# A change to a kernel

A Trainium2 kernel in raw Bass. Each change is traced through the code before it is run; then its result is given, and at the end why.

## The inputs

From the reference program:

~~~python
kernel_name = 'mk_decoder_preln_d1_seqx_r4_2dd530'
~~~

The reference program's inputs, by name, type and shape:

~~~text
x: float32 [16, 128, 512]
ctx_1024: float32 [16, 128, 256]
L0_attn_Wq: float32 [256, 512]
L0_attn_Wk: float32 [256, 512]
L0_attn_Wkg1: float32 [16, 512]
L0_attn_Wkg2: float32 [256, 16]
L0_attn_bkg2: float32 [256]
L0_attn_Wv: float32 [512, 512]
L0_attn_Wg: float32 [512, 512]
L0_attn_bg: float32 [512]
L0_attn_Wo: float32 [512, 512]
L0_xattn_Wq: float32 [512, 512]
L0_xattn_bq: float32 [512]
L0_xattn_Wk: float32 [256, 512]
L0_xattn_bk: float32 [512]
L0_xattn_Wv: float32 [256, 512]
L0_xattn_bv: float32 [512]
L0_xattn_Wkv_dca: float32 [256, 1024]
L0_xattn_bkv_dca: float32 [1024]
L0_xattn_qn_w: float32 [32]
L0_xattn_qn_b: float32 [32]
L0_xattn_kn_w: float32 [32]
L0_xattn_kn_b: float32 [32]
L0_xattn_kn_dca_w: float32 [32]
L0_xattn_kn_dca_b: float32 [32]
L0_xattn_Wo: float32 [512, 512]
L0_xattn_bo: float32 [512]
L0_ffn_Wg: float32 [512, 4]
L0_ffn_bg: float32 [4]
L0_ffn_W1: float32 [4, 512, 2048]
L0_ffn_W2: float32 [4, 2048, 512]
~~~

## The kernel

This version passes the check below. Parts that the changes do not touch are left out, as marked.

~~~python
from contextlib import ExitStack
import concourse.bass as bass
from concourse import mybir
ALU = mybir.AluOpType
ACT = mybir.ActivationFunctionType
AX = mybir.AxisListType
F32 = mybir.dt.float32
F16 = mybir.dt.float16
I32 = mybir.dt.int32
U16 = mybir.dt.uint16
def decoder_layer(nc, stage_out, x, ctx_t, dca_t, w_attn, w_ctx, w_kg2, b_kg2, b_g, b_q, b_kv, b_dca,
                  cols_n, b_o, w_gate, b_gate, w1, w2, out):
    B, L, D = x.shape
    P = 128
    KC = D // P
# ... lines 16 to 49 left out
    with ExitStack() as ctx:
# ... lines 51 to 57 left out
        ident = keep("ident", [P, P])
# ... lines 59 to 84 left out
        head_cols = sb("head_cols", [P, 6])
# ... lines 86 to 140 left out
        qraw = sb("qraw", [P, D])
        qsq = sb("qsq", [P, HEADS, DV + 1])
        qT = sb("qT", [P, KC, L])
# ... lines 144 to 166 left out
        dca32 = flat(qT).rearrange("p (k n) -> p k n", k=CC)
        dca_h = flat(ch).rearrange("p (k n) -> p k n", k=CC)
        dca_l = flat(cl).rearrange("p (k n) -> p k n", k=CC)
        dca_o = [qraw[:, :], flat(pT[2]), flat(kT), vx[1][:, :]]
# ... lines 171 to 253 left out
        psum_all = ctx.enter_context(nc.psum_tensor("ps", [P, 4 * 1024], F32))
# ... lines 255 to 258 left out
        c0, c1 = psum[3][:, 0:512], psum[3][:, 512:1024]
        SCORE_PS = (b1, b0, a0, d0)
        CROSS_PS = (b0, d1, c0, c1)
# ... lines 262 to 288 left out
        qn_r, qT_ps, qT_r = map(sem, ("qn_r", "qT_ps", "qT_r"))
# ... lines 290 to 318 left out
        def after(eng, signal, b, nth=1, per=1, ago=0):
            if not isinstance(b, int) or b >= ago:
                eng.wait_ge(signal, per * (b - ago) + nth)
        def first(b, n):
            return isinstance(b, int) and b == n
        def turn_bank(n):
            return b1 if n >= 5 and n % 2 else a0
        def on(stage, step, *args):
            if stage:
                step(stage, *args)
        def reload_group(b):
            return [g for g, bs in enumerate(RELOADS) if b in bs][0]
        def pipeline(eng, body, drain, first={}):
            def fixed(t):
                return [(t - k, (t - k) % 2, (t - k) // 2) if 0 <= t - k < B else None for k in range(LAGS)]
            for t in range(LAGS):
                if t in first:
                    first[t]()
# ... lines 337 to 351 left out
        CENTRED = {4: 2 * KC + 2, 5: 2 * KC + 4, "kv bias": 2 * KC + 6, 6: 2 * KC + 8, "q bias": 2 * KC + 10}
# ... lines 353 to 368 left out
        consts_b = [(bq_sb[:, :], b_q.partition_broadcast(BROW)), (bo_sb[:, :], b_o.partition_broadcast(P)),
                    (bkv_sb[0:KEYS, :], b_kv.partition_broadcast(KEYS)), (bkv_sb[KEYS:P, :], b_dca.partition_broadcast(NDCA)),
                    (head_cols[:, :], cols_n), *[(wgate_sb[:, k, 0:E], w_gate[:, k * P:(k + 1) * P].rearrange("e p -> p e")) for k in range(KC)],
# ... lines 372 to 400 left out
        def _(sp):
# ... lines 402 to 414 left out
            with nc.allow_non_contiguous_dma(reason="the bias of the decay as a row"):
# ... lines 416 to 531 left out
        def _(pool):
            pool.memset(ident[:, :], 0.0).then_inc(pool_const, 1)
# ... lines 534 to 547 left out
            pool.affine_select(out=ident[:, :], in_=ident[:, :], compare_op=ALU.not_equal, fill=1.0, base=0,
# ... lines 549 to 555 left out
            def deviation(s, n):
                b, par, half = s
                after(pool, stat[n], b, nth=3, per=3)
                pool.tensor_tensor(vare[n][:, :], aggr[n][:, 1:2], eps_row[:, n:n + 1], ALU.add).then_inc(dev[n], 1)
# ... lines 560 to 563 left out
                if n == 0 and first(b, 1):
# ... lines 565 to 575 left out
            def k_decay(s):
# ... lines 577 to 585 left out
                if first(b, 0):
                    centre(4)
                if first(b, 1):
# ... lines 589 to 598 left out
            def k_bias(s):
# ... lines 600 to 602 left out
                if first(b, 0):
                    pool.wait_ge(cent, CENTRED["kv bias"])
                pool.tensor_tensor(kraw[:, :], kraw[:, :], bkv_sb[:, 0:D], ALU.add).then_inc(kb_r, 1)
            def v_bias(s):
# ... lines 607 to 609 left out
                pool.tensor_tensor(vx[par][:, :], vx[par][:, :], bkv_sb[:, D:2 * D], ALU.add).then_inc(vb_r, 1)
            def out_bias(s):
                b, par, half = s
                after(pool, xn2_r, b)
                pool.tensor_tensor(x_all[:, seq(b)], x_all[:, seq(b)], bo_sb[:, :], ALU.add).then_inc(xbo_r, 1)
# ... lines 615 to 730 left out
        def _(act):
            def split_hi(n):
# ... lines 733 to 737 left out
                for src, hi, lo in split_parts(n):
                    last = act.activation(hi, src, ACT.Copy, scale=WS)
                last.then_inc(stage_hi, 1)
            def weights_attention():
                act.wait_ge(consts_a1_in, 16 * len(consts_a1))
                act.activation(wkg1h[:, :, 0:DK], KG_STAGE, ACT.Copy, scale=WS).then_inc(stage_hi, 1)
            def second_hi():
                act.wait_ge(dca_in, 16)
                act.activation(dca_h, dca32, ACT.Copy, scale=XS).then_inc(dca_split, 1)
                split_hi(4)
            def second_out():
                for t in range(4):
                    act.wait_ge(dca_ps, t + 1)
                    act.activation(dca_o[t], psum[2 + t // 2][:, (t % 2) * 512:(t % 2 + 1) * 512], ACT.Copy, scale=UN).then_inc(dca_out, 1)
# ... lines 752 to 754 left out
            def take(dst, ps, scale, done):
                act.activation(dst, ps, ACT.Copy, scale=scale).then_inc(done, 1)
            def cols(ps):
                return ps.rearrange("p (k n) -> p k n", k=KC)
            def x_hi(s):
                after(act, xt_ps, s[0])
                take(xth[:, :, :], cols(a0), XS, xth_r)
                if first(s[0], 0):
                    split_hi(0)
            def kg1_out(s):
                after(act, kg1_ps, s[0])
                if first(s[0], 0):
                    act.wait_ge(pool_const, 5)
                act.activation(kg1[:, :], a1[:, 0:L], ACT.Identity, scale=UN, bias=kg_one[:, :]).then_inc(kg1_r, 1)
                if first(s[0], 0):
                    split_hi(1)
            def log_sigmoid(s):
                b, par, half = s
                after(act, kg2_ps, b)
                act.activation(zl[:, :], a0[:, 0:QK], ACT.Abs).then_inc(lsig, 1)
                after(act, lsig, b, nth=1, per=3)
                act.activation(zl[:, :], zl[:, :], ACT.Exp, scale=-1.0).then_inc(lsig, 1)
                after(act, lsig, b, nth=2, per=3)
                act.activation(zl[:, :], zl[:, :], ACT.Ln, bias=1.0).then_inc(lsig, 1)
                if first(b, 0):
                    split_hi(2)
            def q_decay(s):
                after(act, sums, s[0], nth=3, per=3)
                act.activation(eq[:, :], dq[:, :], ACT.Exp, scale=1.0 / NORM).then_inc(eq_r, 1)
                if first(s[0], 1):
                    second_out()
            def k_decay(s):
                after(act, dk_r, s[0])
                act.activation(dk[:, :, :], dk[:, :, :], ACT.Exp, scale=1.0 / NORM).then_inc(dke_r, 1)
                if first(s[0], 0):
                    split_hi(3)
                if first(s[0], 1):
                    split_hi(6)
            def v_out(s):
                b, par, half = s
                after(act, v_ps, b)
                take(v[par][:, :], a1, UN, v_r)
            def gate_sigmoid(s):
                b, par, half = s
                after(act, gf_r, b, nth=2, per=2)
                act.activation(ge[:, :], ge[:, :], ACT.Exp, scale=-1.0).then_inc(ge_r, 1)
                after(act, ge_r, b, nth=1, per=3)
                act.activation(ge[:, :], ge[:, :], ACT.Ln, bias=1.0).then_inc(ge_r, 1)
                after(act, ge_r, b, nth=2, per=3)
                act.activation(ge[:, :], ge[:, :], ACT.Exp, scale=-1.0).then_inc(ge_r, 1)
                if first(b, 0):
                    split_hi(5)
            def ramp_hi(s):
                if first(s[0], 0):
                    second_hi()
            def row_norm(s, n, dst, done):
                b, par, half = s
                after(act, dev[n], b, nth=3, per=3)
                if n == 2:
                    after(act, x3_st, b, nth=16, per=16, ago=1)
                act.activation(act_pad[:, n:n + 1], rstd[n][:, :], ACT.Copy)
                act.activation(dst[:, :], x_all[:, seq(b)], ACT.Identity, scale=rstd[n][:, :], bias=shift_row[n][:, :]).then_inc(done, 1)
            def o_out(s):
                after(act, oT_ps, s[0])
                take(oT[:, :, :], cols(b0), 1.0, oT_r)
            def o_square(s):
                square(osq[:, :, 1:DV + 1], heads(b1), o_ps, s[0], hq[0])
            def o_hi(s):
                after(act, ot_ps, s[0])
                take(oth[:, :, :], cols(b0), XS, oth_r)
            def ctx_hi(s):
                b, par, half = s
                after(act, ctx_in[par], half, nth=16, per=16)
                after(act, kv_ps, b, nth=2, per=2, ago=1)
                act.activation(cth[:, :, :], ctx32[par][:, :, :], ACT.Copy, scale=XS).then_inc(cth_r, 1)
            def kv_out(s):
                b, par, half = s
                after(act, kv_ps, b, nth=1, per=2)
                take(kraw[0:KEYS, :], c0[0:KEYS], UN, kv_ev)
                after(act, kv_ps, b, nth=2, per=2)
                take(vx[par][0:KEYS, :], c1[0:KEYS], UN, kv_ev)
            def k_square(s):
                square(ksq[:, :, 0:DV], heads(kraw[:, :]), kb_r, s[0], hq[1])
            def k_out(s):
                after(act, kT_ps, s[0])
                act.activation(kT[:, :, 0:KEYS], cols(c0)[:, :, 0:KEYS], ACT.Identity, scale=head_cols[:, 2:3], bias=head_cols[:, 3:4])
                act.activation(kT[:, :, KEYS:L], cols(c0)[:, :, KEYS:L], ACT.Identity, scale=head_cols[:, 4:5], bias=head_cols[:, 5:6]).then_inc(kT_r, 1)
            def x2_hi(s):
                after(act, x2_ps, s[0])
                take(x2h[:, :, :], cols(c0), XS, x2h_r)
                if first(s[0], 0):
                    split_hi(7)
            def q_square(s):
                b, par, half = s
                if isinstance(b, int) and b == 0:
                    act.wait_ge(dca_stored, 64)
                after(act, q_ps, b)
# ... lines 852 to 858 stand in the diff
                half_p = pr[par][:, rnd * 1024:(rnd + 1) * 1024]
                act.activation(half_p, half_p, ACT.Exp, scale=XSCALE).then_inc(exp_r[rnd], 1)
            def p_out(s, r):
                after(act, pT_ps, s[0], nth=r + 1, per=4)
                take(pT[r][:, :, :], cols(d0 if r % 2 else d1), 1.0, pT_r)
            def c_hi(s):
                after(act, pv_ps, s[0])
                take(ch[:, :, :], cols(d1), XS, ch_r)
            def rows_out(n):
                act.wait_ge(x3_ps, n + 1)
                if n >= 2:
                    act.wait_ge(part_ps, n - 1)
                elif n == 1:
                    act.wait_ge(qk_r, B)
                take(rows_T[n % 2], turn_bank(n), 1.0, x3T_r)
            def parts_out(n):
                act.wait_ge(part_ps, n + 1)
                take(lgT[:, :], a1[:, 0:L], 1.0, part_r)
            def body(s):
                on(s[2], k_square)
                on(s[1], ramp_hi)
                on(s[0], row_norm, 0, xn, xn_r)
                on(s[2], q_square)
                on(s[3], p_out, 0)
                on(s[3], p_out, 1)
                on(s[0], x_hi)
                on(s[1], o_out)
                on(s[3], p_out, 2)
                on(s[3], p_out, 3)
                on(s[2], k_out)
# ... lines 889 to 894 stand in the diff
                on(s[0], v_out)
                on(s[0], q_decay)
                on(s[1], o_hi)
                on(s[0], k_decay)
                on(s[3], row_norm, 2, xn3, xn3_r)
                on(s[2], exponents, 1)
                on(s[1], kv_out)
                on(s[1], row_norm, 1, xn2, xn2_r)
                on(s[0], ctx_hi)
                on(s[1], x2_hi)
            def head_deviation(s, n):
                after(act, hv[n], s[0])
                act.activation(hln[n][:, :], hvar[n][:, :], ACT.Ln, bias=0.0).then_inc(hdev[n], 1)
                after(act, hdev[n], s[0], nth=1, per=2)
                act.activation(hrs[n][:, :], hln[n][:, :], ACT.Exp, scale=-0.5).then_inc(hdev[n], 1)
            def drain(p, q, r):
                k_square(q)
                head_deviation(q, 1)
                q_square(q)
                p_out(p, 0)
                head_deviation(q, 2)
                p_out(p, 1)
                o_out(r)
                rows_out(0)
                p_out(p, 2)
                k_out(q)
                p_out(p, 3)
                parts_out(0)
                q_out(q)
                rows_out(1)
                c_hi(p)
                o_square(r)
                head_deviation(r, 0)
                gate_sigmoid(r)
                parts_out(1)
                rows_out(2)
                parts_out(2)
                rows_out(3)
                o_hi(r)
                exponents(q, 0)
                exponents(q, 1)
                parts_out(3)
                kv_out(r)
                row_norm(r, 1, xn2, xn2_r)
                rows_out(4)
                x2_hi(r)
                k_square(r)
                rows_out(5)
                head_deviation(r, 1)
                parts_out(4)
                row_norm(p, 2, xn3, xn3_r)
                q_square(r)
                parts_out(5)
                rows_out(6)
                head_deviation(r, 2)
                k_out(r)
                rows_out(7)
                parts_out(6)
                p_out(q, 0)
                p_out(q, 1)
                q_out(r)
                parts_out(7)
                rows_out(8)
                p_out(q, 2)
                p_out(q, 3)
                c_hi(q)
                exponents(r, 0)
                parts_out(8)
                rows_out(9)
                exponents(r, 1)
                parts_out(9)
                rows_out(10)
                rows_out(11)
                parts_out(10)
                parts_out(11)
                rows_out(12)
                p_out(r, 0)
                p_out(r, 1)
                p_out(r, 2)
                p_out(r, 3)
# ... lines 975 to 988 left out
            def split_piece(e, n):
                _, dst, _, k = w_piece(e, n)
                act.wait_ge(*loaded(e, n))
                act.activation(dst, staging(e, n).rearrange("p (k n) -> p k n", k=k), ACT.Copy, scale=WS).then_inc(w_hi, 1)
            def tokens_hi(e):
                for t in range(4):
                    act.wait_ge(xgT_ps, 4 * e + (t + 1))
                    act.activation(xgh[:, :, t * P:(t + 1) * P], cols(psum[t % 2][:, 0:512]),
                                   ACT.Copy, scale=XS).then_inc(xgh_r, 1)
            def gelu(e, f):
# ... lines 999 to 1002 left out
                act.activation(hg[f % NH], H_PS[f % NH], ACT.Gelu, scale=UN).then_inc(hg_r, 1)
# ... lines 1004 to 1024 left out
        def _(pe):
            def mm3(o, lh, ll, rh, rl, first, last):
                nc.tensor.matmul(o, lh, rh, start=first, stop=False)
                nc.tensor.matmul(o, lh, rl, start=False, stop=False)
                return nc.tensor.matmul(o, ll, rh, start=False, stop=last)
            def turn(ps, src, done):
                for c in range(KC):
                    last = nc.tensor.transpose(ps[:, c * P:(c + 1) * P], src[:, c * P:(c + 1) * P], ident[:, :])
                last.then_inc(done, 1)
            def rows(ps, xh, xl, col, done, opens=True, ks=range(KC)):
                for k in ks:
                    last = mm3(ps, xh[:, k, :], xl[:, k, :], wh[:, k, col:col + D], wl[:, k, col:col + D], opens and k == 0, k == KC - 1)
                if k == KC - 1:
                    last.then_inc(done, 1)
            def second_kv():
                pe.wait_ge(stage_lo, LOWS.index(4) + 2)
                pe.wait_ge(dca_split, 2)
                for t in range(4):
                    ps = psum[2 + t // 2][:, (t % 2) * 512:(t % 2 + 1) * 512]
                    tok = slice((t // 2) * P, (t // 2 + 1) * P)
                    col = slice((t % 2) * D, (t % 2 + 1) * D)
                    for k in range(CC):
                        last = mm3(ps, dca_h[:, k, tok], dca_l[:, k, tok], dca_w[0][k][:, col], dca_w[1][k][:, col], k == 0, k == CC - 1)
# ... lines 1048 to 1051 left out
            def warm(n):
                unit = ident[:, :].bitcast(F16)[:, 0:P]
                for i in range(n):
                    nc.tensor.matmul(c1, unit, unit.unsqueeze(1).to_broadcast([P, 4, P]), start=True, stop=True)
            def a1_turn(s):
# ... lines 1057 to 1061 left out
                turn(a0, xn[:, :], xt_ps)
                if first(b, 0):
                    warm(10)
            def a1_kg1(s):
# ... lines 1066 to 1074 left out
                if first(b, 0):
# ... lines 1076 to 1086 left out
            def a1_kg2(s):
# ... lines 1088 to 1093 left out
                last.then_inc(kg2_ps, 1)
                if first(b, 0):
                    warm(5)
            def a1_v(s):
                b, par, half = s
                weights(b, 0)
                rows(a1, xth, xtl, C_V, v_ps)
                if first(b, 1):
                    second_kv()
            def a1_g(s, ks):
                b, par, half = s
                weights(b, 2)
                after(pe, v_r, b)
                rows(a1, xth, xtl, C_G, g_ps, ks=ks)
            def a2_scores(s):
                b, par, half = s
                after(pe, qk_r, b)
                for c in range(2):
                    for i in reversed(range(NBLK)):
                        for r in range(4):
                            rw = slice(32 * r, 32 * r + 32)
                            w = max(KTW[i], 3 * BLK)
                            o = SCORE_PS[r][0:w, c * 256:(c + 1) * 256].rearrange("p (e t) -> p e t", e=2)[:, :, i * BLK:(i + 1) * BLK]
                            last = nc.tensor.matmul(o, kt[par][rw, c, KTO[i]:KTO[i] + w],
                                                    qeo[par][rw, c * NBLK + i, :, :], start=True, stop=True)
                last.then_inc(sc_ps, 1)
            def a2_o(s):
                b, par, half = s
                after(pe, scm_r, b, nth=MASKS, per=MASKS)
                after(pe, v_r, b)
                sc = scm[:, :].rearrange("p (r c e t) -> p r c e t", r=4, c=2, e=2)
                for h in range(HEADS):
                    j, e = h // 2, h % 2
                    n, c = h % 4, h // 4
                    last = nc.tensor.matmul(b0[n * DV:(n + 1) * DV, c * L:(c + 1) * L], v[par][:, h * DV:(h + 1) * DV],
                                            sc[:, j % 4, j // 4, e, :], start=True, stop=True)
                last.then_inc(oT_ps, 1)
            def a2_o_turn(s):
                after(pe, oT_r, s[0])
                turn(b1, oT[:, :, :].rearrange("p k n -> p (k n)"), o_ps)
            def a2_turn(s):
                after(pe, og_r, s[0])
                if not first(s[0], B - 1):
                    after(pe, shift, s[0], nth=2, per=4, ago=1)
                turn(b0, od[:, :], ot_ps)
            def a2_wo(s):
                b, par, half = s
                weights(b, 3)
                after(pe, otl_r, b)
                rows(b1, oth, otl, C_O, wo_ps)
            def b1_kv(s):
                b, par, half = s
                weights(b, 5)
                if isinstance(b, int) and b == 0:
                    pe.wait_ge(dca_out, 4)
                after(pe, ctl_r, b)
                after(pe, shift, b, nth=4, per=4, ago=1)
                for n, ps in enumerate((c0, c1)):
                    col = slice(n * D, (n + 1) * D)
                    for k in range(CC):
                        last = mm3(ps[0:KEYS, :], cth[:, k, :], ctl[:, k, :], wch[:, k, col], wcl[:, k, col], k == 0, k == CC - 1)
                    last.then_inc(kv_ps, 1)
            def b1_x(s):
                b, par, half = s
                after(pe, xn2_r, b)
                after(pe, kv_ev, b, nth=1, per=2)
                turn(c0, xn2[:, :], x2_ps)
            def b1_q(s):
                b, par, half = s
                weights(b, 6)
                after(pe, kv_ev, b, nth=2, per=2)
                if isinstance(b, int) and b == 0:
                    pe.wait_ge(bq_r, 2)
                nc.tensor.matmul(c1, row_w[:, :], bq16[:, :], start=True, stop=False)
                after(pe, x2l_r, b)
                rows(c1, x2h, x2l, C_XQ, q_ps, False)
            def b1_kT(s):
                after(pe, kn_r, s[0])
                turn(c0, kraw[:, :], kT_ps)
            def b1_qT(s):
# ... lines 1174 to 1183 stand in the diff
                        rw = slice(32 * r, 32 * r + 32)
                        last = nc.tensor.matmul(CROSS_PS[r][:, c * P:c * P + L], qT[rw, c, :], kT[rw, c, :], start=True, stop=True)
                last.then_inc(xs_ps, 1)
            def b1_scores_round(s, rnd):
                b, par, half = s
# ... lines 1189 to 1195 stand in the diff
                        last = nc.tensor.matmul((c0, c1)[r % 2][:, c * P:c * P + L], qT[rw, c, :], kT[rw, c, :], start=True, stop=True)
                last.then_inc(xs_ps, 1)
            def b2_turn(s, r):
                b, par, half = s
                after(pe, pr_r[r // 2], b)
                if r >= 2:
                    after(pe, pT_r, b, nth=r - 1, per=4)
                elif r == 1:
                    after(pe, x2_r, b, ago=1)
                    if not isinstance(b, int) or b + 2 < B:
                        after(pe, scm_r, b, nth=D0_MASK, per=MASKS, ago=-2)
                else:
                    after(pe, cl_r, b, ago=1)
                ps = d0 if r % 2 else d1
                pg = pr[par][:, :].rearrange("p (m n) -> p m n", n=L)
                for i in range(4):
                    rr, c = 2 * (r // 2) + i % 2, 2 * (r % 2) + i // 2
                    last = nc.tensor.transpose(ps[:, i * L:(i + 1) * L], pg[:, rr * KC + c, :], ident[:, :])
                last.then_inc(pT_ps, 1)
            def b2_pv(s):
                b, par, half = s
                after(pe, pT_r, b, nth=4, per=4)
                after(pe, vb_r, b)
                for h in range(HEADS):
                    c, rr = h // 4, h % 4
                    last = nc.tensor.matmul(d1[32 * rr:32 * rr + 32, c * L:(c + 1) * L], vx[par][:, h * DV:(h + 1) * DV],
                                            pT[2 * (rr // 2) + c // 2][:, 2 * (c % 2) + rr % 2, :], start=True, stop=True)
                last.then_inc(pv_ps, 1)
            def b2_wo(s):
                b, par, half = s
                weights(b, 7)
                after(pe, cl_r, b)
                rows(d0, ch, cl, C_XO, xo_ps)
            def row_turn(n):
                b = ROUTED[n]
                if b < EARLY:
                    g = reload_group(b)
                    pe.wait_ge(x_in[g], 16 * (1 + len(RELOADS[g])))
                else:
                    pe.wait_ge(xn3_r, b + 1)
                if n == 0:
                    pe.wait_ge(scm_r, MASKS * (B - 1) + A0_MASK)
                elif turn_bank(n) is b1 and n == 5:
                    pe.wait_ge(x1_r, B)
                else:
                    pe.wait_ge(x3T_r, n if n < 5 else n - 1)
                turn(turn_bank(n), ring[b % RING] if b < EARLY else xn3[:, :], x3_ps)
            def row_parts(n):
                if n == 0:
                    pe.wait_ge(consts_b_in, 16 * len(consts_b))
                    pe.wait_ge(gf_r, 2 * (B - 1) + 1)
                pe.wait_ge(x3T_r, n + 1)
                x3 = rows_T[n % 2].rearrange("p (k n) -> p k n", k=KC)
                for k in range(KC):
                    last = nc.tensor.matmul(a1[32 * k:32 * k + 32, 0:L], wgate_sb[:, k, :], x3[:, k, :], start=True, stop=True)
                last.then_inc(part_ps, 1)
            def row_logits(n):
                b = ROUTED[n]
                if n == 0:
                    pe.wait_ge(pool_const, 7 + KC)
                pe.wait_ge(part_r, n + 1)
                nc.tensor.matmul(LOGITS[:, b * E:(b + 1) * E], lgT[:, :], sum_e[:, :], start=True, stop=True).then_inc(lg_ps, 1)
            def body(s):
                on(s[1], a2_scores)
                on(s[2], b1_q)
                on(s[3], b2_turn, 0)
                on(s[3], b2_turn, 1)
                on(s[0], a1_turn)
                on(s[1], a2_o)
                on(s[3], b2_turn, 2)
                on(s[3], b2_turn, 3)
                on(s[2], b1_kT)
                on(s[3], b2_pv)
                on(s[0], a1_kg1)
                on(s[1], a2_o_turn)
                on(s[2], b1_qT)
                on(s[0], a1_kg2)
                on(s[2], b1_scores)
                on(s[3], b2_wo)
                on(s[0], a1_v)
# ... lines 1276 to 1278 left out
                if s[1] and first(s[1][0], 0):
# ... lines 1280 to 1285 left out
            def keep_busy(ps, n):
                for i in range(n):
                    nc.tensor.matmul(ps, same_e[:, :, :].rearrange("p e r -> p (e r)"),
# ... lines 1289 to 1408 left out
            def token_turn(e, t):
                if not (isinstance(e, int) and e == 0 and t < 2):
                    pe.wait_ge(xgl_r, 4 * e + (t - 1))
                turn(psum[t % 2][:, 0:512], xg32[:, t, :], xgT_ps)
# ... lines 1413 to 1477 left out
            keep_busy(c1, 26)
            for t in range(4):
                pe.wait_ge(xg_in[t], 16)
                token_turn(0, t)
                keep_busy(c1, 3)
# ... lines 1483 to 1487 left out
        def _(dve):
# ... lines 1489 to 1499 left out
            dve.tensor_scalar(pair_half[:, 0:1], half_id[:, :], -UN / DK, UN, ALU.mult, ALU.add).then_inc(dve_const, 1)
# ... lines 1501 to 1503 left out
            def low(dst, src, scale, hi):
                return dve.scalar_tensor_tensor(dst, src, scale, hi, ALU.mult, ALU.subtract)
            def centre_heads(ap, sums_ap, n):
                dve.tensor_reduce(sums_ap, ap, AX.X, ALU.add).then_inc(cent, 1)
                dve.wait_ge(cent, 2 * n - 1)
                return dve.scalar_tensor_tensor(ap, sums_ap.unsqueeze(len(sums_ap.shape)).to_broadcast(list(sums_ap.shape) + [DV]),
                                                -1.0 / DV, ap, ALU.mult, ALU.add).then_inc(cent, 1)
# ... lines 1511 to 1514 left out
            def means(n):
                dve.wait_ge(stage_in[n % NSTAGE], 16 * (n // NSTAGE + 1))
                for i in range(pieces[n][3]):
                    last = dve.tensor_reduce(cent_mean(n, i), heads(staged(n)[:, i, 0:D]), AX.X, ALU.add)
# ... lines 1519 to 1521 left out
            def split_low(n):
                dve.wait_ge(stage_hi, n + 2)
                for src, hi, lo in split_parts(n):
                    last = low(lo, src, WS, hi)
                last.then_inc(stage_lo, 1)
# ... lines 1527 to 1534 left out
            def bias_kv():
                dve.wait_ge(consts_b_in, 16 * len(consts_b))
                centre_heads(heads(bkv_sb[:, 0:D]), cent_sums[:, 1, :], CENTRED["kv bias"] // 2)
            def bias_q():
                centre_heads(heads(bq_sb[:, :]), cent_sums[0:BROW, 0, :], CENTRED["q bias"] // 2)
                dve.wait_ge(cent, CENTRED["q bias"])
# ... lines 1541 to 1545 left out
            def cols(ps):
                return ps.rearrange("p (k n) -> p k n", k=KC)
# ... lines 1548 to 1558 left out
            def head_var(s, n, sq):
                after(dve, hq[n], s[0])
                dve.tensor_reduce(hvar[n][:, :], sq[:, :, :], AX.X, ALU.add).then_inc(hv[n], 1)
            def head_norm(s, n, dst, src, done, scale=1.0):
                after(dve, hdev[n], s[0], nth=2, per=2)
                dve.scalar_tensor_tensor(heads(dst[:, :]), heads(src), DV ** 0.5 * scale, per_head(hrs[n][:, :]), ALU.mult, ALU.mult).then_inc(done, 1)
            def a1_stats(s):
                b, par, half = s
                if isinstance(b, int):
                    for n in x_loaded(b):
                        dve.wait_ge(x_in[n], 16)
                row_stats(0, x_all[:, seq(b)], b)
                if first(b, 1):
                    second_low()
                if first(b, 0):
                    centre_first()
            def a1_low(s):
                after(dve, xth_r, s[0])
                low(xtl[:, :, :], cols(a0), XS, xth[:, :, :]).then_inc(xtl_r, 1)
                if first(s[0], 0):
                    split_low(0)
                if first(s[0], 1):
                    means(5)
            def a1_weights(s):
                if first(s[0], 0):
                    split_low(1)
            def a1_sums(s):
                b, par, half = s
                after(dve, lsig, b, nth=3, per=3)
                dve.scalar_tensor_tensor(lsg[:, :], a0[:, 0:QK], 0.0, zl[:, :], ALU.min, ALU.subtract).then_inc(sums, 1)
                after(dve, sums, b, nth=1, per=3)
                dve.tensor_tensor_scan(G[:, :], carry[:, :], lsg[:, :], 0.0, ALU.mult, ALU.add).then_inc(sums, 1)
                after(dve, sums, b, nth=2, per=3)
                G3 = G[:, :].rearrange("p (n t) -> p n t", t=BLK)
                m = BLK // 2 - 1
                dve.tensor_tensor(dq[:, :].rearrange("p (n t) -> p n t", t=BLK), G3,
                                  G3[:, :, m:m + 1].to_broadcast([P, 2 * NBLK, BLK]), ALU.subtract).then_inc(sums, 1)
                if first(b, 0):
                    split_low(2)
                    means(4)
                if first(b, 1):
                    means(6)
            def a1_decayed(s):
                b, par, half = s
                after(dve, qk_ps, b)
                after(dve, eq_r, b)
                blocks = lambda ap: ap.rearrange("p (n t) -> p n t", t=BLK)
                for e in range(2):
                    dve.scalar_tensor_tensor(qeo[par][:, :, e, :], blocks(a0[:, 0:QK]), pair_half[:, e:e + 1], blocks(eq[:, :]),
                                             ALU.mult, ALU.mult)
                after(dve, dke_r, b)
                k3 = a0[:, QK:2 * QK].rearrange("p (c t) -> p c t", c=2)
                for i in range(NBLK):
                    w = slice(KTO[i], KTO[i] + KTW[i])
                    last = dve.scalar_tensor_tensor(kt[par][:, :, w], k3[:, :, 0:KTW[i]], GLA_SCALE * UN, dk[:, :, w],
                                                    ALU.mult, ALU.mult)
                last.then_inc(qk_r, 1)
                if first(b, 1):
                    split_low(6)
            def a1_gate(s):
                after(dve, g_ps, s[0])
                dve.scalar_tensor_tensor(gf[:, :], a1, UN, bg_sb[:, :], ALU.mult, ALU.add).then_inc(gf_r, 1)
            def a1_gate_floor(s):
                after(dve, gf_r, s[0], nth=1, per=2)
                dve.tensor_scalar(ge[:, :], gf[:, :], GATE_FLOOR, None, ALU.max).then_inc(gf_r, 1)
                if first(s[0], 0):
                    bias_kv()
            def a2_mask(s, part):
                if part == D0_MASK:
                    wait_apart(sc_ps, s[0] + 1)
                groups = lambda ap: ap.rearrange("p (g t) -> p g t", t=2 * L)
                src, lo, n = {D0_MASK: (d0, 1536, 2), A0_MASK: (a0, 1024, 2), MASKS: (psum[1][:, :], 0, 4)}[part]
                mask = causal[:, :, :].bitcast(I32).rearrange("p e t -> p (e t)").unsqueeze(1).to_broadcast([P, n, 2 * L])
                dve.copy_predicated(groups(scm[:, lo:lo + n * 2 * L]), mask, groups(src)).then_inc(scm_r, 1)
            def a2_norm(s):
                head_norm(s, 0, od, b1, on_r)
            def a2_low(s):
                after(dve, oth_r, s[0])
                low(otl[:, :, :], cols(b0), XS, oth[:, :, :]).then_inc(otl_r, 1)
                if first(s[0], 0):
                    bias_q()
# ... lines 1640 to 1645 stand in the diff
                b, par, half = s
                wait_apart(x1_r, b + 1)
                row_stats(1, x_all[:, seq(b)], b)
            def b1_ctx(s):
                b, par, half = s
                after(dve, cth_r, b)
                low(ctl[:, :, :], ctx32[par][:, :, :], XS, cth[:, :, :]).then_inc(ctl_r, 1)
# ... lines 1653 to 1660 stand in the diff
                after(dve, x2h_r, s[0])
                low(x2l[:, :, :], cols(c0), XS, x2h[:, :, :]).then_inc(x2l_r, 1)
            def b1_q_norm(s):
# ... lines 1664 to 1670 stand in the diff
                dve.wait_ge(xs_ps, 2 * b - EARLY + rnd) if late else after(dve, xs_ps, b)
                s3 = (c0_c1 if rnd or late else b0_d1).rearrange("p (h k) -> p h k", k=L)
                p3 = pr[par][:, rnd * 1024:(rnd + 1) * 1024].rearrange("p (h k) -> p h k", k=L)
                hh8 = slice(rnd * 8, rnd * 8 + 8)
                parts = ((0, slice(0, KEYS), KEYS), (1, slice(KEYS, L), NDCA))
                for n, ks, w in parts:
                    last = dve.tensor_reduce(mx[:, n, hh8], s3[:, :, ks], AX.X, ALU.max)
                last.then_inc(shift, 1)
                after(dve, shift, b, nth=2 * rnd + 1, per=4)
                for n, ks, w in parts:
                    last = dve.tensor_tensor(p3[:, :, ks], s3[:, :, ks], mx[:, n, hh8].unsqueeze(2).to_broadcast([P, 8, w]), ALU.subtract)
                last.then_inc(shift, 1)
            def b1_sums(s, rnd):
                b, par, half = s
                p3 = pr[par][:, rnd * 1024:(rnd + 1) * 1024].rearrange("p (h k) -> p h k", k=L)
                hh8 = slice(rnd * 8, rnd * 8 + 8)
                after(dve, exp_r[rnd], b)
                for n, ks in ((0, slice(0, KEYS)), (1, slice(KEYS, L))):
                    last = dve.tensor_reduce(sm[:, n, hh8], p3[:, :, ks], AX.X, ALU.add)
                last.then_inc(norm[rnd], 1)
                after(dve, norm[rnd], b, nth=1, per=2)
                dve.reciprocal(rc[:, :, hh8], sm[:, :, hh8]).then_inc(norm[rnd], 1)
            def b2_low(s):
                after(dve, ch_r, s[0])
                low(cl[:, :, :], cols(d1), XS, ch[:, :, :]).then_inc(cl_r, 1)
            def b2_residual(s):
                b, par, half = s
                after(dve, xo_ps, b)
                after(dve, xbo_r, b)
                dve.scalar_tensor_tensor(x_all[:, seq(b)], d0, UN, x_all[:, seq(b)], ALU.mult, ALU.add).then_inc(x2_r, 1)
            def b2_stats(s):
                b, par, half = s
                wait_apart(x2_r, b + 1)
                row_stats(2, x_all[:, seq(b)], b)
            def body(s):
                on(s[2], b1_low)
                on(s[0], a1_stats)
                on(s[2], head_var, 1, ksq)
                on(s[1], a2_mask, D0_MASK)
                on(s[1], a2_mask, A0_MASK)
                on(s[1], a2_mask, MASKS)
                on(s[2], head_var, 2, qsq)
                on(s[2], b1_k_norm)
                on(s[1], a1_gate)
                on(s[0], a1_low)
                on(s[1], a1_gate_floor)
                on(s[2], b1_q_norm)
                on(s[3], b2_low)
                on(s[2], b1_q_out)
                on(s[1], head_var, 0, osq)
                on(s[1], b1_ctx)
                on(s[0], a1_weights)
                on(s[2], b1_softmax, 0)
                on(s[1], a2_norm)
                on(s[3], b2_residual)
                on(s[3], b2_stats)
                on(s[0], a1_sums)
                on(s[1], a2_low)
                on(s[2], b1_softmax, 1)
                on(s[1], a2_residual)
                on(s[1], b1_stats)
                on(s[2], b1_sums, 0)
                on(s[0], a1_decayed)
                on(s[2], b1_sums, 1)
            cents = [2 * (KC + len(POOL_CENTRED) + 2)]
            def chained(ins):
                cents[0] += 1
                ins.then_inc(cent, 1)
                dve.wait_ge(cent, cents[0])
            def refined(s, n):
                after(dve, hdev[n], s[0], nth=2, per=2)
                chained(dve.scalar_tensor_tensor(newton[n][:, :], hvar[n][:, :], 0.0, hrs[n][:, :], ALU.add, ALU.mult))
                chained(dve.scalar_tensor_tensor(newton[n][:, :], newton[n][:, :], -0.5, hrs[n][:, :], ALU.mult, ALU.mult))
                chained(dve.scalar_tensor_tensor(hrs[n][:, :], newton[n][:, :], 1.5, hrs[n][:, :], ALU.add, ALU.mult))
            def last_probs(s):
                b, par, half = s
                after(dve, norm[1], b, nth=2, per=2)
                p3 = pr[par][:, 1024:2048].rearrange("p (h k) -> p h k", k=L)
                for n, ks, w in ((0, slice(0, KEYS), KEYS), (1, slice(KEYS, L), NDCA)):
                    last = dve.tensor_tensor(p3[:, :, ks], p3[:, :, ks], rc[:, n, 8:16].unsqueeze(2).to_broadcast([P, 8, w]), ALU.mult)
# ... lines 1751 to 1807 left out
            link(dve.tensor_tensor(lg, LOGITS.rearrange("p (b e) -> p b e", e=E), bgate_sb[:, :].unsqueeze(1).to_broadcast([P, B, E]), ALU.add))
# ... lines 1809 to 1815 left out
            link(dve.tensor_tensor(flat(cmp_gt), flat(cmp_gt), flat(cmp_eq), ALU.add))
            link(dve.tensor_reduce(rank[:, :, :], cmp_gt[:, :, :, :], AX.X, ALU.add))
# ... lines 1818 to 1821 left out
            link(dve.tensor_reduce(l2[:, :], ohl[:, :, :], AX.X, ALU.add))
# ... lines 1823 to 1825 left out
            link(dve.tensor_scalar(den[:, :], ed[:, :], 1.0, None, ALU.add))
# ... lines 1827 to 1831 left out
            link(dve.tensor_tensor(score[:, :, :], score[:, :, :], sc2[:, :, :], ALU.add))
# ... lines 1833 to 1852 left out
            def candidates(n):
                part, shift_by, R = ROUNDS[n]
                return dve.scalar_tensor_tensor(cand[n % 2][:, 0:R, :], step_id[:, 0:R, :], float(2 ** shift_by),
                                                thr_half[:, part, :].unsqueeze(1).to_broadcast([P, R, E]), ALU.mult, ALU.add)
# ... lines 1857 to 1894 left out
            link(dve.tensor_tensor_scan(flat4(running), flat4(restart), total, 0.0, ALU.mult, ALU.add))
            all_gt = running[:, 0, :, B - 1]
            link(dve.tensor_tensor(flat4(place), flat4(running), total, ALU.subtract))
            link(dve.tensor_tensor(flat4(place), flat4(place), within, ALU.add))
            dve.tensor_scalar(ties[:, :], all_gt, -1.0, float(CAP), ALU.mult, ALU.add)
            dve.tensor_tensor(slot1[:, :], slot0[:, :], all_gt, ALU.add)
            link(dve.tensor_tensor(pos_gt[:, :, :], place[:, 0], per_e(slot0[:, :]), ALU.add))
            link(dve.tensor_tensor(take[:, :, :], place[:, 1], per_e(ties[:, :]), ALU.is_le))
            dve.tensor_tensor(take[:, :, :], take[:, :, :], picked[:, 1], ALU.mult)
            link(dve.tensor_tensor(pos_eq[:, :, :], place[:, 1], per_e(slot1[:, :]), ALU.add))
            dve.tensor_tensor(pos_gt[:, :, :], pos_gt[:, :, :], picked[:, 0], ALU.mult)
            link(dve.tensor_tensor(pos_eq[:, :, :], pos_eq[:, :, :], take[:, :, :], ALU.mult))
            link(dve.scalar_tensor_tensor(posT[:, :, :], pos_gt[:, :, :], FAR, pos_eq[:, :, :], ALU.add, ALU.add))
# ... lines 1908 to 1934 left out
            def token_slots():
                link(dve.tensor_scalar(taken[:, :, :], rank[:, :, :], 2.0, None, ALU.is_lt))
                link(dve.tensor_copy(upto[:, :, 0], taken[:, :, 0]))
                for e in range(1, E):
                    link(dve.tensor_tensor(upto[:, :, e], upto[:, :, e - 1], taken[:, :, e], ALU.add))
                for k in range(2):
                    link(dve.scalar_tensor_tensor(by_id[k][:, :, :], upto[:, :, :], float(k + 1), taken[:, :, :], ALU.is_equal, ALU.mult))
                for k in range(2):
                    link(dve.tensor_tensor(sel_k[:, :, :], by_id[k][:, :, :], posT[:, :, :].rearrange("p e b -> p b e"), ALU.mult))
                    link(dve.tensor_reduce(idx[:, k, :], sel_k[:, :, :], AX.X, ALU.add))
# ... lines 1945 to 1947 left out
            def token_weights():
                for k in range(2):
                    link(dve.tensor_tensor(sel_k[:, :, :], by_id[k][:, :, :], score[:, :, :], ALU.mult))
                    link(dve.tensor_reduce(w_raw[:, k, :], sel_k[:, :, :], AX.X, ALU.add))
# ... lines 1952 to 1958 left out
            def tokens_low(e):
                for t in range(4):
                    dve.wait_ge(xgh_r, 4 * e + (t + 1))
                    tk = slice(t * P, (t + 1) * P)
                    low(xgl[:, :, tk], cols(psum[t % 2][:, 0:512]), XS, xgh[:, :, tk]).then_inc(xgl_r, 1)
# ... lines 1964 to 1973 left out
            def last_results():
# ... lines 1975 to 1977 left out
                for t in range(CAP // P):
# ... lines 1979 to 1982 left out
                    dve.scalar_tensor_tensor(y_sb[:, t, :], psum[2 + t // 2][:, (t % 2) * 512:(t % 2 + 1) * 512], slot_w[:, t:t + 1],
                                             xg32[:, t, :], ALU.mult, ALU.add).then_inc(y_ev, 1)
# ... lines 1985 to 2022 left out
            def combine(k, b):
# ... lines 2024 to 2026 left out
                dve.scalar_tensor_tensor(x_all[:, b * D:(b + 1) * D], yg[b], wk[:, k, b:b + 1],
                                         x_all[:, b * D:(b + 1) * D], ALU.mult, ALU.add).then_inc(comb, 1)
# ... lines 2029 to 2072 left out
~~~

## The check

Each version is built for the chip and then run in the instruction-level simulator with its race detector on. The run must end, and the outputs must be finite and agree with the reference within bounds. A version can fail by a data race, a semaphore race, a deadlock, NaN or inf, wrong values, a read of memory that it has not written, or a refusal by the build. The simulator fills memory that was never written with NaN and refuses most reads of bytes that still belong to an earlier tile.

## Change 1, to the kernel above

~~~diff
--- before.py
+++ after.py
@@ -852,7 +852,11 @@
                 act.activation(qsq[:, :, 0:DV], heads(c1), ACT.Square, scale=UN).then_inc(hq[2], 1)
             def q_out(s):
                 after(act, qT_ps, s[0])
-                act.activation(qT[:, :, :], cols(c0), ACT.Identity, scale=head_cols[:, 0:1], bias=head_cols[:, 1:2]).then_inc(qT_r, 1)
+                act.activation(qT[:, 0:2, :], cols(c0)[:, 0:2, :], ACT.Identity, scale=head_cols[:, 0:1], bias=head_cols[:, 1:2])
+                act.activation(qT[:, 2:4, :], cols(c1)[:, 2:4, :], ACT.Identity, scale=head_cols[:, 0:1], bias=head_cols[:, 1:2]).then_inc(qT_r, 2)
+            def q_out_half(s):
+                after(act, qT_ps, s[0])
+                act.activation(qT[:, 2:4, :], cols(c1)[:, 2:4, :], ACT.Identity, scale=head_cols[:, 0:1], bias=head_cols[:, 1:2]).then_inc(qT_r, 1)
             def exponents(s, rnd):
                 b, par, half = s
                 after(act, shift, b, nth=2 * rnd + 2, per=4)
@@ -889,6 +893,7 @@
                 on(s[3], c_hi)
                 on(s[0], kg1_out)
                 on(s[1], o_square)
+                on(s[2], q_out_half)
                 on(s[0], log_sigmoid)
                 on(s[1], gate_sigmoid)
                 on(s[2], exponents, 0)
@@ -1174,10 +1179,13 @@
                 b, par, half = s
                 after(pe, qn_r, b)
                 after(pe, kT_r, b)
-                turn(c0, qraw[:, :], qT_ps)
+                for c in range(KC):
+                    ps = c0 if c < 2 else c1
+                    last = nc.tensor.transpose(ps[:, c * P:(c + 1) * P], qraw[:, c * P:(c + 1) * P], ident[:, :])
+                last.then_inc(qT_ps, 1)
             def b1_scores(s):
                 b, par, half = s
-                after(pe, qT_r, b)
+                after(pe, qT_r, b, nth=2, per=2)
                 after(pe, cl_r, b, ago=1)
                 for c in range(KC):
                     for r in range(4):
@@ -1189,7 +1197,7 @@
                 if rnd:
                     after(pe, shift, b, nth=2, per=4)
                 else:
-                    after(pe, qT_r, b)
+                    after(pe, qT_r, b, nth=2, per=2)
                 for c in range(KC):
                     for r in (2 * rnd, 2 * rnd + 1):
                         rw = slice(32 * r, 32 * r + 32)
@@ -1640,6 +1648,8 @@
                     split_low(5)
             def a2_residual(s):
                 b, par, half = s
+                if first(b, 1):
+                    split_low(7)
                 after(dve, wo_ps, b)
                 dve.scalar_tensor_tensor(x_all[:, seq(b)], b1, UN, x_all[:, seq(b)], ALU.mult, ALU.add).then_inc(x1_r, 1)
             def b1_stats(s):
@@ -1653,8 +1663,6 @@
                 if first(b, 0):
                     split_low(4)
                     split_low(3)
-                if first(b, 1):
-                    split_low(7)
             def b1_k_norm(s):
                 head_norm(s, 1, kraw, kraw[:, :], kn_r)
             def b1_low(s):
@@ -1664,7 +1672,7 @@
                 head_norm(s, 2, qraw, c1, qn_r, UN)
             def b1_q_out(s):
                 after(dve, qT_ps, s[0])
-                dve.tensor_scalar(qT[:, :, :], cols(c0), head_cols[:, 0:1], head_cols[:, 1:2], ALU.mult, ALU.add).then_inc(qT_r, 1)
+                dve.tensor_scalar(qT[:, 0:2, :], cols(c0)[:, 0:2, :], head_cols[:, 0:1], head_cols[:, 1:2], ALU.mult, ALU.add).then_inc(qT_r, 1)
             def b1_softmax(s, rnd):
                 b, par, half = s
                 late = isinstance(b, int) and b > EARLY
~~~

### Trace

1. The hunks, in order.
 - Act `q_out` (drain): one activation over `qT` from c0 becomes two, `qT[:, 0:2]` from c0 and `qT[:, 2:4]` from c1, with `then_inc(qT_r, 2)` on the second. A new `q_out_half` covers `qT[:, 2:4]` from c1 and increments `qT_r` by 1.
 - Act body: `on(s[2], q_out_half)` between `o_square` and `log_sigmoid`.
 - PE `b1_qT`: blocks 0 and 1 are transposed into c0, blocks 2 and 3 into c1; one `qT_ps` increment on the last.
 - PE `b1_scores` and `b1_scores_round`: the wait on `qT_r` becomes `nth=2, per=2`.
 - DVE `a2_residual` gains `split_low(7)` at b == 1; the end of `b1_ctx` loses it.
 - DVE `b1_q_out`: only `qT[:, 0:2]` from c0, still +1.

2. Shapes. `KC` blocks of `P` columns fill a 512-column bank, so KC = 4. `cols(c1)[:, 2:4, :]` is c1 columns 256 to 511, and the transposes with c = 2, 3 write `ps[:, 256:384]` and `ps[:, 384:512]` of c1. On the c0 side columns 0 to 255 are both written and read. The halves 0:2 and 2:4 cover all of `qT`, and no unwritten PSUM column is read. ScalarE reading PSUM and writing SBUF is legal, and the PSUM page of the Trainium skill lists that access.

3. Does `qT_r` count right? In the body each b gives DVE +1 and Act +1, so b = 0 ends at 2, b = 1 at 4, and a middle b at 2b+2. The wait is `per * b + nth` = 2b+2. In the drain, Act runs `q_out(q)` and `q_out(r)`, +2 each. The old `q_out` was +1 over all of `qT`, and a second writer in the DVE drain would have made the old count disagree with `after(pe, qT_r, b)`. The drain of the DVE is left out, but the old count fixes it: no `b1_q_out` there. The count ends at 2B.

4. Can the wait be met by the wrong pair, for instance two DVE increments? DVE's increment for b+1 needs `qT_ps` at b+2, raised by `b1_qT(b+1)`. That comes on the PE queue after `b1_scores(b)`, which waits for 2b+2. So both increments of b have landed before either one of b+1 can start. The wait needs both, in whichever order they arrive. No semaphore race follows.

5. Is `then_inc(qT_r, 2)` acceptable on a compute instruction? The overview page of the Trainium skill says that compute semaphores step by 1, as a general rule. No printed line of the passing code steps a compute semaphore by 2. The call takes a count, and DMA increments use 16 with it. The printed lines cannot settle whether the build refuses 2; this remains a small build risk.

6. In `q_out` the first activation carries no increment. `k_out` has the same form, two activations with the increment on the last. The evidence is ScalarE's strict FIFO queue, which the TensorE page of the Trainium skill states. The two write disjoint halves and read different banks. The consumer waits for the second, whose completion follows the first in that queue.

7. Is c1 free when `b1_qT` writes it? Its last contents are the q projection from `b1_q`. The readers are Act `q_square` (`heads(c1)`, increments `hq[2]`) and DVE `b1_q_norm` (reads c1, increments `qn_r`). `b1_qT` waits for `qn_r`. `head_norm` waited for `hdev[2]`, which in the printed drain form follows `hv[2]`; `head_var` raised that after `hq[2]`. Both readers are done before the first transpose into c1. The body's producer of `hdev` is in left-out lines, but the values `hrs[2]` come from `hvar[2]`, so the chain holds there too.

8. Does anything overwrite c1 before Act reads it? After `b1_qT` the PE body issues `a1_kg2`, then `b1_scores`. `a1_kg2` calls `warm(5)`, which writes c1, but only under `first(b, 0)` with s[0], at t = 0; stage 2 begins at t = 2. `second_kv` writes c0 and c1 at s[0] = 1, t = 1, also before. `b1_scores` writes c0 and c1 through `CROSS_PS`, and it waits for both halves. `b1_scores_round(0)` does the same. Round 1 waits for `shift`, which follows round 0. The PE drain order is left out, so a `keep_busy(c1, ...)` inside it cannot be excluded; the printed `keep_busy(c1, 26)` comes later, before the expert tokens.

9. Bank collisions: DVE reads c0 and Act reads c1, which are different banks. Both start after `qT_ps`, carried by the last transpose. The TensorE page of the Trainium skill says that matmuls complete in program order, so the c0 transposes are finished too.

10. Reuse of `qT`. The write for b+1 waits for `qT_ps` of b+1, behind `b1_scores(b)` on PE, so its reads are over. For b = 0, `dca32` is `flat(qT)`: Act `second_hi` reads it at t = 1, and DVE runs `second_low` at t = 1 (its body is left out). `q_out_half(0)` at t = 2 depends on `qn_r`, raised by DVE later in its own queue. Both are ordered. `head_cols` comes by DMA; DVE waits for `consts_b_in` in `bias_kv` at t = 1, before the `qn_r` that leads to the new Act read.

11. Does the new Act wait close a cycle? `q_out_half` needs `b1_qT`, which needs `kT_r` (Act `k_out`, earlier in the body) and `qn_r`. The `qn_r` path passes DVE `a1_low`, which needs `x_hi`, also earlier on Act. PE before `b1_qT` has `b2_pv`, `a1_kg1` and `a2_o_turn`, fed by `p_out`, `x_hi` (through `a1_low`) and `o_out`, all earlier on Act. The next Act item, `log_sigmoid`, already waited for `kg2_ps`, which PE raises after `b1_qT`. So Act already depended on `b1_qT` at that spot. DVE `b1_q_out` then needs `c_hi` through `b2_low`, which also precedes. No cycle.

12. `split_low(7)`. Order of `stage_lo`: t = 0 gives 0, 1, 2. At t = 1, `b1_ctx(0)` gives 4, 3; `a2_low(0)` is followed by `split_low(5)`; `a1_decayed(1)` gives 6. At t = 2 the old place was `b1_ctx(1)` and the new one is `a2_residual(1)`. Between them no printed split at t = 2 runs, so 7 stays last and `LOWS.index` is unaffected. Its wait `stage_hi` 9 is met by `x2_hi(0)` at t = 1. The user `weights(b, 7)` is in `b2_wo(0)`, at t = 3. `split_low(7)` stands before the `wo_ps` wait, so it needs nothing from it. SP's loads that could wait for it are left out; no printed line needs it earlier.

13. Weighing. No race, unwritten read or cycle was found. The riskiest new access is Act's read of c1 after PE reuses that bank. It is closed by `after(pe, qn_r, b)` before the write and by `after(pe, qT_r, b, nth=2, per=2)` before the next write. The remaining doubts are the increment of 2 and the unseen PE drain. The forecast is a pass.

Verdict before the run: it passes the check (chance of passing: 82 in 100).

### Result

The version passed the check.

## Why change 1 passed

A near version failed with a data race:

~~~text
PsumBankConflict: PSUM bank conflict (core 0): Activation READ(ps) and the earlier DVE READ(ps) both use PSUM bank 6, partitions 0-31, and nothing orders them: the earlier instruction is DVE instruction #110 and engine Activation is only synchronized with DVE instructions through #109.
[cut]
~~~

From that version to this one:

~~~diff
--- before.py
+++ after.py
@@ -853,8 +853,9 @@
             def q_out(s):
                 after(act, qT_ps, s[0])
-                act.activation(qT[:, :, :], cols(c0), ACT.Identity, scale=head_cols[:, 0:1], bias=head_cols[:, 1:2]).then_inc(qT_r, 2)
+                act.activation(qT[:, 0:2, :], cols(c0)[:, 0:2, :], ACT.Identity, scale=head_cols[:, 0:1], bias=head_cols[:, 1:2])
+                act.activation(qT[:, 2:4, :], cols(c1)[:, 2:4, :], ACT.Identity, scale=head_cols[:, 0:1], bias=head_cols[:, 1:2]).then_inc(qT_r, 2)
             def q_out_half(s):
                 after(act, qT_ps, s[0])
-                act.activation(qT[:, 2:4, :], cols(c0)[:, 2:4, :], ACT.Identity, scale=head_cols[:, 0:1], bias=head_cols[:, 1:2]).then_inc(qT_r, 1)
+                act.activation(qT[:, 2:4, :], cols(c1)[:, 2:4, :], ACT.Identity, scale=head_cols[:, 0:1], bias=head_cols[:, 1:2]).then_inc(qT_r, 1)
             def exponents(s, rnd):
                 b, par, half = s
@@ -1179,5 +1180,8 @@
                 after(pe, qn_r, b)
                 after(pe, kT_r, b)
-                turn(c0, qraw[:, :], qT_ps)
+                for c in range(KC):
+                    ps = c0 if c < 2 else c1
+                    last = nc.tensor.transpose(ps[:, c * P:(c + 1) * P], qraw[:, c * P:(c + 1) * P], ident[:, :])
+                last.then_inc(qT_ps, 1)
             def b1_scores(s):
                 b, par, half = s
~~~

The likeliest break was the split evacuation itself: in the body, DVE `b1_q_out` and Act `q_out_half` both wait only for `qT_ps`, so nothing orders one against the other.

What keeps it right is `ps = c0 if c < 2 else c1` in `b1_qT`. DVE reads `cols(c0)[:, 0:2, :]` and Act reads `cols(c1)[:, 2:4, :]`. `c0` and `c1` are the two 512-column halves of `psum[3]`, which are separate 2 KiB banks.

The near version kept `turn(c0, qraw[:, :], qT_ps)` and let Act read `cols(c0)[:, 2:4, :]`. Its message reports Activation READ against DVE READ, unordered, in PSUM bank 6. By the layout that is `c0`, the seventh of eight banks. It gives only "DVE instruction #110", so the pair is likely `q_out_half` and `b1_q_out`. Disjoint columns do not help. The skill's PSUM page counts collisions per bank and quadrant, reads against reads included, and the message agrees.

Before the change one engine evacuated the whole of the transposed queries from `c0` in the body: DVE, in `b1_q_out`.

Moving half into `c1` is safe because `after(pe, qn_r, b)` follows the readers of the projection there. The next `b1_scores` waits with `after(pe, qT_r, b, nth=2, per=2)`, for both halves.

The trace in hindsight. The forecast was right. Step 9 decided it: "DVE reads c0 and Act reads c1, which are different banks". Steps 7 and 8 close the reuse of `c1`. Recounted: `qT_r` reaches 2b+2 per sequence, and the `stage_hi` wait of `split_low(7)` is 9, met by one increment of `weights_attention` plus splits 0 to 7.

The pass settles step 5's build doubt about `then_inc(qT_r, 2)`; on a chip it is not run, and the skill's overview page gives steps of 1. It also settles the unseen PE drain of step 8 for the simulator. Steps 3, 7, 8, 10 and 12 lean in part on left-out lines: the DVE drain, the body's producer of `hdev`, the PE drain, `second_low` and SP's loads. Step 6 infers completion order from ScalarE's FIFO queue.

To carry over. When a change splits one PSUM evacuation between ScalarE and VectorE on the same signal, check that the two halves lie in different banks (or quadrants), since disjoint columns of one bank still collide even for two reads. Then check that every earlier reader of the newly used bank is waited for and that the next writer waits for both halves.
